# A change to a kernel

A Trainium2 kernel in raw Bass. Each change is traced through the code before it is run; then its result is given, and at the end why.

## The inputs

From the reference program:

~~~python
kernel_name = 'mk_gnn_resnorm_d1_gnn_r8_a9337d'
_drawn_inputs = setup_inputs
def setup_inputs(seed: int=0):
    np.random.seed(seed)
    _w = jnp.asarray
    def _rec_inputs():
        import jax
        import jax.numpy as jnp
        _gk = jax.random.key(seed)
        x = -0.000202 + 1 * jax.random.normal(jax.random.fold_in(_gk, 1), (12500, 64), jnp.float32)
        _s = jax.random.randint(jax.random.fold_in(_gk, 2), (100000,), 0, 12500, jnp.int32)
        _d = jax.random.randint(jax.random.fold_in(_gk, 3), (100000,), 0, 12500, jnp.int32)
        _loop = jnp.arange(12500, dtype=jnp.int32)
        src = jnp.concatenate([_s, _d, _loop])
        dst = jnp.concatenate([_d, _s, _loop])
        _o = jnp.argsort(dst, stable=True)
        src = src[_o]
        dst = dst[_o]
        edge_attr_16 = -5.3897e-05 + 0.999841 * jax.random.normal(jax.random.fold_in(_gk, 11), (212500, 16), jnp.float32)
        return (x, src, dst, edge_attr_16)
    x, src, dst, edge_attr_16 = _rec_inputs()
    def _L0_gnn_setup():
        import jax, jax.numpy as jnp
        import numpy as np
        N, E, D, ED, H, O = (12500, 200000, 64, 16, 64, 64)
        key = jax.random.key(seed)
        ks = jax.random.split(key, 8)
        fan_in = 2 * D + ED
        s = 1.0 / np.sqrt(fan_in)
        return {'x': jax.random.normal(ks[0], (N, D), dtype=jnp.float32), 'edge_attr': jax.random.normal(ks[1], (E, ED), dtype=jnp.float32), 'edge_index': jax.random.randint(ks[2], (2, E), 0, N, dtype=jnp.int32), 'W1': jax.random.normal(ks[3], (fan_in, H), dtype=jnp.float32) * s, 'b1': jnp.zeros((H,), dtype=jnp.float32), 'W2': jax.random.normal(ks[4], (2 * H + ED, H), dtype=jnp.float32) * s, 'b2': jnp.zeros((H,), dtype=jnp.float32), 'W3': jax.random.normal(ks[5], (2 * H + ED, O), dtype=jnp.float32) * s, 'b3': jnp.zeros((O,), dtype=jnp.float32)}
    _L0_gnn_all = _L0_gnn_setup()
    _L0_gnn_in = {k: v for k, v in _L0_gnn_all.items() if k in ('W1', 'b1', 'W2', 'b2', 'W3', 'b3')}
    del _L0_gnn_all
    return {'x': x, 'src': src, 'dst': dst, 'edge_attr_16': edge_attr_16, 'L0_gnn_W1': _L0_gnn_in['W1'], 'L0_gnn_b1': _L0_gnn_in['b1'], 'L0_gnn_W2': _L0_gnn_in['W2'], 'L0_gnn_b2': _L0_gnn_in['b2'], 'L0_gnn_W3': _L0_gnn_in['W3'], 'L0_gnn_b3': _L0_gnn_in['b3']}
def setup_inputs(seed=0):
    import zlib
    import numpy as np
    out = dict(_drawn_inputs(seed))
    spreads = {'L0_gnn_b1': (0.0, 0.1), 'L0_gnn_b2': (0.0, 0.577), 'L0_gnn_b3': (0.0, 0.8)}
    factors = {}
    for name, (base, spread) in spreads.items():
        noise = np.random.default_rng([zlib.crc32(name.encode()), seed]).standard_normal(out[name].shape)
        drawn = base * np.exp(spread * noise) if base else spread * noise
        out[name] = jnp.asarray(drawn.astype(out[name].dtype))
    for name, factor in factors.items():
        out[name] = (out[name] * factor).astype(out[name].dtype)
    return out
~~~

## The kernel

This version passes the check below. Parts that the changes do not touch are left out, as marked.

~~~python
import concourse.bass as bass
from concourse import mybir
from contextlib import ExitStack
def gnn_kernel(nc, x, src, dst, edge_attr, weights, out):
    fp32 = mybir.dt.float32
# ... lines 6 to 11 stand in the diff
    ACT = mybir.ActivationFunctionType
    X = mybir.AxisListType.X
    N, D = x.shape
    E, ED = edge_attr.shape
    P = nc.NUM_PARTITIONS
    LAYERS = len(weights)
    L = 125
    TILES = N // L
    T = 4
    B = T * L
    BATCHES = TILES // T
# ... lines 23 to 28 left out
    FAR = 125
    DENSE = B - FAR
    NEAR = 5
    GW = DENSE // NEAR
    BUILDS = DENSE // W
# ... lines 34 to 38 left out
    assert PIECES * SPAN == BATCHES and RUN * SPAN == L and PIECE * RUN == BUILDS
    COLUMNS = (TILES + 1) * DENSE
    BLOCK = -(-COLUMNS // 4) * 4
    PIECE_AT = [0, 16, 24, 32, 40]
# ... lines 43 to 48 stand in the diff
    PER_BATCH = NEAR + 1
    GROUPS = BATCHES * PER_BATCH
    GROUP_CHUNKS = GW // W
    GROUP = P * J
    FAR_GROUP = P * FJ
    STEPS = E // P
    TABLE = -(-(STEPS + 1) // 4) * 4
    TABLE_Q = TABLE // 4
    BANK = 512
    assert TABLE_Q <= BANK and COLS <= BANK and E % P and NEAR * GROUP_CHUNKS * W == DENSE
    PARTS = 3
# ... lines 60 to 62 left out
    DMA = 16
    LOWS = 5
    KEY_RING = 7
    RING = 4
    BUILD = 5
    AROWS = 3 * ED + 1
    OWN = D + AROWS
# ... lines 70 to 80 left out
    S = D + ED + 1
    rows_d = [nc.dram_tensor(f"rows_{n}", (BATCHES, L, T, D), fp32).ap() for n in range(1, LAYERS)]
    feats = [x] + [nc.dram_tensor(f"feats_{n}", (N, D), fp32).ap() for n in range(1, LAYERS)]
    counts = nc.dram_tensor("counts", (BATCHES, L, WORDS), bf16).ap()
    parts_d = [nc.dram_tensor(f"parts_{n}", (N, PARTS * D), bf16).ap() for n in range(LAYERS)]
    attr_sums = nc.dram_tensor("attr_sums", (BATCHES, AROWS, B), fp32).ap()
# ... lines 87 to 90 left out
    with ctx:
        def sb(name, shape, dt=fp32):
# ... lines 93 to 103 stand in the diff
        slots = second.bitcast(fp32).rearrange("p (b c) -> p b c", b=BATCHES)
        keys = slots[:, :, 0:BUILDS]
        lows = second.rearrange("p (b c) -> p b c", b=BATCHES)[:, :, 2 * BUILDS:3 * BUILDS]
        x_stage = slots[0:L, :, SLOT // 2 - T * D:SLOT // 2].rearrange("p b (t d) -> p b t d", d=D)
        assert 3 * BUILDS <= SLOT - 2 * T * D
        from_one = sb("from_one", [P, KEYS], fp16)
# ... lines 110 to 120 stand in the diff
        far_src = sb("far_src", [P, BATCHES, FJ], i32)
        far_dst = sb("far_dst", [P, BATCHES, FJ], i32)
        w_src = [sb(f"w_src{n}", [2 * D, D]) for n in range(LAYERS)]
        w_own = [sb(f"w_own{n}", [OWN, D]) for n in range(LAYERS)]
        acc_flat = sb("acc_sb", [P, B])
        acc_sb = acc_flat[:, :]
        own_sb = sb("own_sb", [OWN, 2, B])
        h_rows = sb("h_rows", [L, 2, T, D])
        node_rows = sb("node_rows", [L, 2, T, D])
# ... lines 130 to 135 left out
        var = sb("var", [L, T])
        std = sb("std", [L, T])
        rstd = sb("rstd", [L, T])
        eps = sb("eps", [P, 1])
# ... lines 140 to 147 left out
        def early(width, dt, rows=L):
            at = cursor[0]
# ... lines 150 to 163 left out
        table = sampled[0:1, 0:2 * TABLE].bitcast(i32)
# ... lines 165 to 170 left out
        ps = ctx.enter_context(nc.psum_tensor("ps", [P, 8, BANK], fp32))
        build = ps[:, 0:BUILD, :]
        def acc_ps(g, at=slice(0, DENSE)):
            return ps[:, 5 if g < BATCHES or g % 2 else 0, at]
# ... lines 175 to 207 left out
        parts_stored = [sem(f"parts_stored{n}") for n in range(LAYERS)]
        attr_landed = [sem(f"attr_landed{s}") for s in range(RING)]
# ... lines 210 to 223 left out
        keyed = sem("keyed")
        built = sem("built")
# ... lines 226 to 233 stand in the diff
        x_loaded = [sem(f"x_loaded{k}") for k in range(2)]
        turned = sem("turned")
# ... lines 236 to 238 left out
        parts_ready = sem("parts_ready")
        nodes_ready = sem("nodes_ready")
        nodes_stored = [sem(f"nodes_stored{k}") for k in range(2)]
        dve_step = sem("dve_step")
        var_ready = sem("var_ready")
        std_ready = sem("std_ready")
# ... lines 245 to 247 left out
        ALL = LAYERS * BATCHES
        LAST = (LAYERS - 1) * BATCHES
        def slow_buf(at, width, dt=fp32, rows=P):
# ... lines 251 to 306 left out
        def slow_sp(sp):
            sp.wait_ge(slow_cleared, 1)
            for layer, (w, b) in enumerate(weights):
# ... lines 310 to 326 left out
                with sp.Fori(0, TILES) as t:
# ... lines 328 to 333 left out
                    table = feats[layer + 1] if layer < LAYERS - 1 else out
# ... lines 335 to 425 left out
        def load_h(engine, g):
            layer, b = divmod(g, BATCHES)
            if g >= 2:
                engine.wait_ge(turned, g - 1)
            if layer:
                engine.wait_ge(nodes_stored[(g - BATCHES) % 2], ((g - BATCHES) // 2 + 1) * 2 * DMA)
            table = rows_d[layer - 1][b, :, :, :] if layer else x[b * B:(b + 1) * B, :].rearrange("(t p) d -> p t d", p=L)
            for r in range(2):
                rows = slice(ROWS[r], ROWS[r + 1])
                engine.dma_start(h_rows[rows, g % 2, :, :], table[rows, :, :]).then_inc(h_loaded[g % 2], DMA)
        def load_attr(engine, g):
            b = g % BATCHES
            engine.wait_ge(attr_stored[b % 2], (b // 2 + 1) * DMA)
            if g < BATCHES + 2:
                engine.wait_ge(attr_stored[g % 2], ((g - 2) // 2 + 1) * DMA)
            engine.wait_ge(conv_ready, g - 1)
            engine.dma_start(own_sb[D:OWN, g % 2, :], attr_sums[b, :, :]).then_inc(attr_loaded[g % 2], DMA)
        def load_x(engine, g):
            b = g - LAST
            if b >= 2:
                engine.wait_ge(nodes_ready, g - 1)
            table = x[b * B:(b + 1) * B, :].rearrange("(t p) d -> p t d", p=L)
            for r in range(2):
                rows = slice(ROWS[r], ROWS[r + 1])
                engine.dma_start(x_rows[rows, g % 2, :, :], table[rows, :, :]).then_inc(x_loaded[g % 2], DMA)
        def store_nodes(engine, g):
            layer, b = divmod(g, BATCHES)
            if layer < LAYERS - 1:
                table = rows_d[layer][b, :, :, :]
            else:
                table = out[b * B:(b + 1) * B, :].rearrange("(t p) d -> p t d", p=L)
            engine.wait_ge(nodes_ready, g + 1)
            for r in range(2):
                rows = slice(ROWS[r], ROWS[r + 1])
                engine.dma_start(table[rows, :, :], node_rows[rows, g % 2, :, :]).then_inc(nodes_stored[g % 2], DMA)
        def store_attr(engine, b):
            engine.wait_ge(attr_kept, b + 1)
            engine.dma_start(attr_sums[b, :, :], own_sb[D:OWN, b % 2, :]).then_inc(attr_stored[b % 2], DMA)
        def store_parts(engine, g):
            layer, b = divmod(g, BATCHES)
            engine.wait_ge(parts_ready, g + 1)
# ... lines 467 to 475 stand in the diff
        def landed_of(n):
            return sum(2 if m % PER_BATCH < NEAR else 1 for m in range(n % RING, n + 1, RING)) * DMA
        def masked_of(n):
            return n // PER_BATCH * NEAR + min(n % PER_BATCH + 1, NEAR)
        def far_masked_of(g):
# ... lines 481 to 486 stand in the diff
            every = dst[0:STEPS * P].rearrange("(k e) -> e k", e=P)
            with nc.allow_non_contiguous_dma("every P-th target"):
                sp.dma_start(table[:, 0:STEPS], every[0:1, :]).then_inc(table_loaded, DMA)
                sp.dma_start(table[:, STEPS:STEPS + 1], dst[STEPS * P:STEPS * P + 1].rearrange("(a e) -> a e", a=1)
# ... lines 491 to 494 left out
            for n, (w, b) in enumerate(weights):
                sp.dma_start(w_own[n][0:D, :], w[0:D, :]).then_inc(w_loaded, DMA)
                sp.dma_start(w_own[n][OWN - 1:OWN, :], b.rearrange("(a d) -> a d", a=1)).then_inc(w_loaded, DMA)
                for half in range(2):
# ... lines 499 to 517 stand in the diff
            x_table = parts_d[0].rearrange("(t p) c -> p t c", p=L)
            for half in range(2):
                rows = slice(ROWS[half], ROWS[half + 1])
                sp.dma_start(x_table[rows, :, :], parts[rows, 0, :, :, :].rearrange("p t a d -> p t (a d)")
                             ).then_inc(parts_stored[0], DMA)
# ... lines 523 to 536 left out
            def load_group(n):
                s = n % RING
                if n >= RING:
                    sp.wait_ge(attr_split, (n - RING + 1) * PARTS)
                    sp.wait_ge(masked, masked_of(n - RING))
# ... lines 542 to 560 left out
            for g in range(BATCHES):
                for k in range(PER_BATCH):
                    n = g * PER_BATCH + k + RING - 1
                    if n < GROUPS:
                        load_group(n)
                    if g >= 1:
                        if k == 0:
                            store_attr(sp, g - 1)
                        elif k == 3 and g + 1 < BATCHES:
# ... lines 570 to 585 stand in the diff
            worse = sp.value_load(bad[0:1, 0:1], min_val=0, max_val=1)
            with sp.If(worse > 0):
                slow_sp(sp)
        @block.gpsimd
        def _(pool):
            nc.gpsimd.iota(first_node[:, 0:LISTS].rearrange("p (i l) -> p i l", l=PIECE), pattern=[[SPAN * B, PIECES], [RUN * W, PIECE]],
                           base=0, channel_multiplier=W, allow_small_or_imprecise_dtypes=True).then_inc(consts_ready, 1)
            nc.gpsimd.iota(first_node[0:BATCHES, LISTS:LISTS + 1], pattern=[[0, 1]], base=DENSE, channel_multiplier=B,
# ... lines 594 to 615 left out
            def gather_rows(g, j):
                layer = g // BATCHES
                if j == 0:
# ... lines 619 to 625 stand in the diff
                    far_rows[:, g % 2, j, :], None, parts_d[layer],
# ... lines 627 to 633 stand in the diff
            def gather_batch(g):
                for j in range(FJ):
# ... lines 636 to 638 left out
            def split_attr(n):
                s, turn = n % RING, n % 2
# ... lines 641 to 645 left out
                into = [attr_parts[:, turn, 0:js, part * ED:(part + 1) * ED] for part in range(PARTS)]
                nc.gpsimd.tensor_copy(into[0], values).then_inc(attr_split, 1)
                pool.wait_ge(attr_split, n * PARTS + 1)
                nc.gpsimd.tensor_tensor(values, values, into[0], ALU.subtract).then_inc(attr_left, 1)
                pool.wait_ge(attr_left, n + 1)
                nc.gpsimd.tensor_copy(into[1], values).then_inc(attr_split, 1)
                pool.wait_ge(attr_split, n * PARTS + 2)
                nc.gpsimd.tensor_tensor(into[2], values, into[1], ALU.subtract).then_inc(attr_split, 1)
# ... lines 654 to 669 left out
        def _(act):
            act.wait_ge(table_spread, 1)
            nc.scalar.copy(table_rows.rearrange("p (q c) -> p q c", q=4), table_ps).then_inc(table_kept, 1)
# ... lines 673 to 683 left out
            def keep_counts(b, n):
# ... lines 685 to 687 left out
                if n == 0 and b >= 2:
                    act.wait_ge(counts_stored[b % 2], b // 2 * 2 * DMA)
                    act.wait_ge(applied, b - 1)
# ... lines 691 to 695 left out
            def store_counts(b):
                act.wait_ge(kept, (b + 1) * BUILDS)
                for r in range(2):
                    rows = slice(ROWS[r], ROWS[r + 1])
                    act.dma_start(counts[b, rows, :], block_words[rows, b % 2, 0:WORDS]
                                 ).then_inc(counts_stored[b % 2], DMA)
            def scale_rows(b):
                act.wait_ge(h_loaded[b % 2], (b // 2 + 1) * 2 * DMA)
                act.wait_ge(deg_kept, b + 1)
                for t in range(T):
                    n = b * T + t
                    last = nc.scalar.mul(h_rows[:, b % 2, t, :], h_rows[:, b % 2, t, :], deg[:, n:n + 1])
                last.then_inc(rows_scaled, 1)
            def make_rows(g):
                act.wait_ge(conv_taken, g + 1)
                if g >= 2:
                    act.wait_ge(nodes_stored[g % 2], g // 2 * 2 * DMA)
                for t in range(T):
                    n = g % BATCHES * T + t
                    last = nc.scalar.activation(node_rows[:, g % 2, t, :], z[:, t, :], ACT.Relu, scale=deg[:, n:n + 1])
                last.then_inc(nodes_ready, 1)
            for g in range(-1, BATCHES):
                for n in range(BUILDS):
                    if g == -1:
                        if n == 4:
                            act.wait_ge(x_left, 1)
                            nc.scalar.copy(x_part(1), x_stage).then_inc(x_mid, 1)
# ... lines 723 to 728 left out
                    if g >= 1 and n == 73:
                        make_rows(g - 1)
# ... lines 731 to 734 left out
            make_rows(BATCHES - 1)
            store_parts(act, BATCHES - 1)
# ... lines 737 to 761 stand in the diff
                slow_act(act)
        @block.vector
        def _(dve):
            steps = [0]
            def ordered(ins):
                ins.then_inc(dve_step, 1)
                steps[0] += 1
                dve.wait_ge(dve_step, steps[0])
# ... lines 770 to 783 left out
            nc.vector.tensor_copy(table_f[:, 0:STEPS + 1], table[:, 0:STEPS + 1]).then_inc(table_ready, 1)
            dve.wait_ge(table_kept, 1)
            def find_bases(lists, rows):
                for k in lists:
                    last = nc.vector.tensor_scalar(below[0:rows, :], table_rows[0:rows, :], first_node[0:rows, k:k + 1], 0.0,
                                                   ALU.is_lt, ALU.add, accum_out=coarse[0:rows, k:k + 1])
                    ordered(last)
                at = coarse[0:rows, lists[0]:lists[-1] + 1]
# ... lines 792 to 897 left out
            def make_far_masks(g, js=slice(0, FJ)):
                b = g % BATCHES
                if js.start == 0:
                    if g < BATCHES:
                        dve.wait_ge(far_dst_loaded[g % 2], (g // 2 + 1) * DMA)
                    if g >= 2:
                        dve.wait_ge(far_summed, g - 1)
                shape = [P, js.stop - js.start, FAR]
                nc.vector.scalar_tensor_tensor(
                    out=far_masks[:, g % 2, js, :],
                    in0=far_dst[:, b, js].rearrange("p (j a) -> p j a", a=1).to_broadcast(shape),
                    scalar=float(b * B + DENSE - 1),
                    in1=from_one[:, 0:FAR].rearrange("p (a n) -> p a n", a=1).to_broadcast(shape),
                    op0=ALU.subtract, op1=ALU.is_equal, saturate=False).then_inc(far_masked, 1)
            def keep_acc(g):
                dve.wait_ge(far_summed, g + 1)
                if g:
                    dve.wait_ge(conv_ready, g)
                nc.vector.tensor_copy(acc_sb, acc_ps(g, slice(0, B))).then_inc(acc_kept, 1)
# ... lines 917 to 924 left out
            def keep_h(g):
                dve.wait_ge(turned, g + 1)
                nc.vector.tensor_copy(own_sb[0:D, g % 2, :], turn_ps).then_inc(h_kept, 1)
# ... lines 928 to 936 left out
            def take_nodes(g):
                dve.wait_ge(conv_ready, g + 1)
                if g:
                    dve.wait_ge(parts_ready, g)
# ... lines 941 to 952 left out
            def node_lows(g):
                dve.wait_ge(dve_step, steps[0])
                nc.vector.tensor_tensor(high_of(g)[2], left[:, :, :], high_of(g)[1], ALU.subtract).then_inc(parts_ready, 1)
            def make_nodes(g):
                layer, b = divmod(g, BATCHES)
                dve.wait_ge(conv_ready, g + 1)
                if g:
                    dve.wait_ge(*((parts_ready, g) if g <= LAST else (nodes_ready, g)))
                if 1 <= g <= LAST:
                    dve.wait_ge(nodes_ready, g)
# ... lines 963 to 969 stand in the diff
                    ordered(nc.vector.tensor_copy(to[1], left[:, :, :]))
                    nc.vector.tensor_tensor(to[2], left[:, :, :], to[1], ALU.subtract).then_inc(parts_ready, 1)
                    return
                n = g - LAST
                dve.wait_ge(x_loaded[g % 2], (n // 2 + 1) * 2 * DMA)
                ordered(nc.vector.tensor_tensor(z[:, :, :], z[:, :, :], x_rows[:, g % 2, :, :], ALU.add))
                ordered(nc.vector.tensor_reduce(mean[:, :], z[:, :, :], axis=X, op=ALU.add))
                ordered(nc.vector.scalar_tensor_tensor(out=z[:, :, :], in0=per_node(mean[:, :]), scalar=-1.0 / D,
                                                       in1=z[:, :, :], op0=ALU.mult, op1=ALU.add))
                ordered(nc.vector.tensor_tensor(left[:, :, :], z[:, :, :], z[:, :, :], ALU.mult))
                nc.vector.tensor_reduce(var[:, :], left[:, :, :], axis=X, op=ALU.add).then_inc(var_ready, 1)
                dve.wait_ge(std_ready, n + 1)
                ordered(nc.vector.reciprocal(rstd[:, :], std[:, :]))
                dve.wait_ge(nodes_stored[g % 2], g // 2 * 2 * DMA)
                nc.vector.tensor_tensor(node_rows[:, g % 2, :, :], z[:, :, :], per_node(rstd[:, :]), ALU.mult
                                        ).then_inc(nodes_ready, 1)
# ... lines 986 to 1036 left out
            keep_acc(BATCHES - 1)
            keep_deg(BATCHES - 1)
            keep_h(BATCHES - 1)
            make_far_masks(BATCHES)
# ... lines 1041 to 1050 stand in the diff
                slow_dve(dve)
        @block.tensor
        def _(pe):
            pe.wait_ge(consts_ready, 6)
            pe.wait_ge(table_ready, 1)
            for q in range(4):
                last = nc.tensor.matmul(table_ps[:, q, :], ones_row[:, 0:L], table_f[:, q * TABLE_Q:(q + 1) * TABLE_Q],
                                        start=True, stop=True)
            last.then_inc(table_spread, 1)
            def turn_keys(i):
# ... lines 1061 to 1064 left out
                for which, of in enumerate((dst_w, src_w)):
                    made = of[:, lists, P:2 * P].bitcast(fp32)
                    for l in range(PIECE):
                        last = nc.tensor.transpose(ps[:, 6 + which, l * L:(l + 1) * L], made[:, l, :], ident[0:L, 0:L])
                    last.then_inc(keys_turned, 1)
            turn_keys(0)
            pe.wait_ge(w_loaded, (4 + PARTS) * LAYERS * DMA)
            def build_chunk(b, n):
                c = b * BUILDS + n
                pe.wait_ge(keyed, c + 1)
                if c >= BUILD:
                    pe.wait_ge(kept, c - BUILD + 1)
                else:
# ... lines 1078 to 1086 stand in the diff
                            pe.wait_ge(x_split, 1)
                            pe.wait_ge(keys_kept, 2 * PIECES)
                    elif b == 0:
# ... lines 1090 to 1107 stand in the diff
                if k < NEAR:
                    pe.wait_ge(masked, b * NEAR + k + 1)
                else:
                    pe.wait_ge(far_masked, far_masked_of(b))
                pe.wait_ge(attr_split, (group + 1) * PARTS)
# ... lines 1113 to 1115 left out
                js = J if k < NEAR else FJ
                at = slice(k * GW, (k + 1) * GW) if k < NEAR else slice(DENSE, B)
                mask = masks[:, group % 2, :, :] if k < NEAR else far_masks[:, b % 2, :, :]
                for j in range(js):
                    last = nc.tensor.matmul(attr_ps[:, at], attr_parts[:, group % 2, j, 0:AROWS], mask[:, j, :],
                                            start=(j == 0), stop=(j == js - 1))
                last.then_inc(attr_summed, 1)
            def sum_far(g):
                at = slice(DENSE, B)
                pe.wait_ge(far_masked, far_masked_of(g))
                pe.wait_ge(far_landed[g % 2], (g // 2 + 1) * FJ * DMA)
# ... lines 1127 to 1129 left out
                for j in range(FJ):
                    side = j % 2 * D
                    last = nc.tensor.matmul(acc_ps(g, at)[side:side + D, :], far_rows[:, g % 2, j, 2 * D:3 * D],
                                            far_masks[:, g % 2, j, :], start=False, stop=(j >= FJ - 2))
                last.then_inc(far_summed, 1)
            def turn_deg(b):
                pe.wait_ge(attr_kept, b + 1)
                if b:
                    pe.wait_ge(deg_kept, b)
                for t in range(T):
                    last = nc.tensor.matmul(deg_ps[:, t:t + 1], own_sb[D:OWN, b % 2, t * L:(t + 1) * L],
                                            ident[D:OWN, OWN - 1:OWN], start=True, stop=True)
                last.then_inc(deg_turned, 1)
            def turn_h(g):
# ... lines 1144 to 1148 left out
                for t in range(T):
                    last = nc.tensor.transpose(turn_ps[:, t * L:(t + 1) * L], h_rows[:, g % 2, t, :], ident[0:L, 0:L])
                last.then_inc(turned, 1)
            def conv(g, tiles):
                layer, b = divmod(g, BATCHES)
                if tiles[0] == 0:
                    pe.wait_ge(h_kept, g + 1)
                    pe.wait_ge(acc_kept, g + 1)
                    if layer:
                        pe.wait_ge(attr_loaded[g % 2], loads_of(g) * DMA)
                    else:
                        pe.wait_ge(attr_kept, g + 1)
                for t in tiles:
                    at = slice(t * L, (t + 1) * L)
                    nc.tensor.matmul(z_ps[:, t, :], acc_flat[:, at], w_src[layer][:, :], start=True, stop=False)
                    last = nc.tensor.matmul(z_ps[:, t, :], own_sb[:, g % 2, at], w_own[layer][:, :],
                                            start=False, stop=True)
                if tiles[-1] == T - 1:
                    last.then_inc(conv_ready, 1)
            for g in range(-1, BATCHES):
                for u in range(UNITS):
# ... lines 1170 to 1184 left out
                    if g >= 0:
                        last = apply_narrow(g, unit)
                        if u == UNITS - 1:
                            last.then_inc(applied, 1)
                        if u in SUM_AFTER:
                            sum_attr(g, SUM_AFTER.index(u))
                        if u == UNITS - 1:
                            sum_far(g)
                    if g >= 1:
                        if u == 0:
                            turn_deg(g - 1)
                        elif u == 2:
                            turn_h(g - 1)
                        elif 4 <= u < 4 + T:
# ... lines 1199 to 1213 stand in the diff
                    elif g % BATCHES == 1:
                        if q == 0:
# ... lines 1216 to 1230 left out
                if g == BATCHES:
                    pe.wait_ge(flags_ready, 1)
                    nc.tensor.transpose(flag_ps[:, 0:L], flag_rows[:, 0:1], ident[0:L, 0:L])
                    for n in range(2):
                        last = nc.tensor.matmul(flag_ps[:, L + n:L + n + 1], flag_rows[:, 1 + n:2 + n], ones[0:L, :],
                                                start=True, stop=True)
                    last.then_inc(flags_turned, 1)
# ... lines 1238 to 1256 left out
    out = nc.dram_tensor("out_0", inputs["x"].shape, _mybir.dt.float32, kind="ExternalOutput").ap()
# ... lines 1258 to 1261 left out
~~~

## The check

Each version is built for the chip and then run in the instruction-level simulator with its race detector on. The run must end, and the outputs must be finite and agree with the reference within bounds. A version can fail by a data race, a semaphore race, a deadlock, NaN or inf, wrong values, a read of memory that it has not written, or a refusal by the build. The simulator fills memory that was never written with NaN and refuses most reads of bytes that still belong to an earlier tile. The race detector takes semaphore waits and drains, with what follows from them, as order. Queue order serves between TensorE's matmuls and transposes, except in the row-tile case below; on another engine it does not order a compute instruction's write after an earlier compute instruction's read, whatever the distance. It also counts as data races, when nothing orders them, two engines on one PSUM bank and 32-partition quadrant, reads included; two matmuls from different row tiles of one tiling mode into one bank and quadrant; and two Pool instructions in which different Q7 cores both read or both write the same 16 partitions, the cores being counted from each operand's start partition. A wait on an engine's compute instruction covers its earlier compute instructions. Most reads of SBUF or PSUM bytes last written under another tensor's name are refused, padding included.

## Change 1, to the kernel above

~~~diff
--- before.py
+++ after.py
@@ -6,6 +6,7 @@
     bf16 = mybir.dt.bfloat16
     fp16 = mybir.dt.float16
     fp8 = mybir.dt.float8e4
+    fp32r = mybir.dt.float32r
     i32 = mybir.dt.int32
     u8 = mybir.dt.uint8
     ALU = mybir.AluOpType
@@ -43,6 +44,15 @@
     WORDS = TILES * DENSE // 2
     PAUSES = [0, 6, 12]
     QUARTERS = [0, 24, 50, 74, TILES]
+    HALF = TILES // 2
+    SLOTS = 3
+    WIDE = DENSE + 1
+    SPREAD_RING = 3
+    WHOLE = [0, 1, 4, 8, 10, 12, 15, 18, 19, 22]
+    SPLIT = [b for b in range(BATCHES) if b not in WHOLE]
+    UNITS_OF = [[b for b in SPLIT if QUARTERS[q] <= b * T < QUARTERS[q + 1]] for q in range(4)]
+    TILES_OF = [[t for t in range(QUARTERS[q], QUARTERS[q + 1]) if t // T in WHOLE] for q in range(4)]
+    assert all(b * T + T <= QUARTERS[q + 1] for q in range(4) for b in UNITS_OF[q])
     J = 11
     FJ = 18
     ROWS = [0, 112, L]
@@ -93,11 +103,38 @@
             return ctx.enter_context(nc.sbuf_tensor(name, shape, dt))
         def sem(name):
             return ctx.enter_context(nc.semaphore(name))
+        early_at = -(-nc.sbuf_base // 32) * 32
+        attr_stage = sb("attr_stage", [P, RING, FJ * ED])
+        is_low = sb("is_low", [P, 2, LOWS, L], bf16)
+        masks = sb("masks", [P, 2, J, GW], bf16)
+        attr_parts = sb("attr_parts", [P, 2, FJ, AROWS + 1], bf16)
+        dst_stage = sb("dst_stage", [P, RING, J], i32)
+        parts_at = -(-nc.sbuf_base // 32) * 32
         parts_flat = sb("parts", [P, 2 * TILES * PARTS * D], bf16)
         parts = parts_flat[:, :].rearrange("p (k t a d) -> p k t a d", k=2, t=TILES, a=PARTS)
+        HALVES = len(SPLIT) * T * 2 * D * 4
+        halves_at = parts_at + len(SPLIT) * T * PARTS * D * 2 - HALVES
+        assert halves_at % 32 == 0 and halves_at >= early_at + 4 * 768
+        halves = nc.alloc_sbuf_tensor_at("halves", [P, len(SPLIT), T, 2, D], fp32r, offset=halves_at)
+        staged = attr_stage[:, :, :].rearrange("p s c -> p (s c)")[:, 0:T * PARTS * D].bitcast(bf16).rearrange(
+            "p (k t a d) -> p k t a d", k=2, t=T, a=PARTS)
+        def whole_tile(layer, t):
+            return WHOLE.index(t // T) * T + len(SPLIT) * T + t % T if layer == LAYERS - 1 else t
+        blocks_at = -(-nc.sbuf_base // 32) * 32
         blocks_flat = sb("blocks", [P, 2 * BLOCK], fp8)
+        spread_at = -(-(blocks_at + HALF * DENSE) // 32) * 32
+        assert spread_at + SPREAD_RING * T * WIDE * 4 <= blocks_at + BLOCK
+        spread = nc.alloc_sbuf_tensor_at("spread", [P, SPREAD_RING, T, WIDE], fp32r, offset=spread_at)
+        def slot_at(n):
+            return [BLOCK, BLOCK + HALF * DENSE, 0][n % SLOTS]
+        def half_of(g, t):
+            return 2 * (g - BATCHES) + t // HALF
+        def counted(g, t, tiles=1):
+            at = slot_at(half_of(g, t)) + t % HALF * DENSE
+            return blocks_flat[0:L, at:at + tiles * DENSE].rearrange("p (t s) -> p t s", t=tiles)
         blocks = blocks_flat[:, :].rearrange("p (k c) -> p k c", k=2)[:, :, 0:COLUMNS].rearrange("p k (t s) -> p k t s", s=DENSE)
-        block_words = blocks_flat[:, :].bitcast(bf16).rearrange("p (k c) -> p k c", k=2)
+        block_flat_words = blocks_flat[:, :].bitcast(bf16)
+        block_words = block_flat_words.rearrange("p (k c) -> p k c", k=2)
         block_codes = blocks_flat[:, :].bitcast(u8).rearrange("p (k c) -> p k c", k=2)[:, :, TILES * DENSE:COLUMNS]
         SLOT = T * PARTS * D
         second = parts_flat[:, TILES * PARTS * D:2 * TILES * PARTS * D]
@@ -110,11 +147,6 @@
         ident = sb("ident", [P, P])
         is_key_flat = sb("is_key", [P, KEY_RING * (COLS + 1)], bf16)
         is_key = is_key_flat[:, :].rearrange("p (k c) -> p k c", k=KEY_RING)
-        is_low = sb("is_low", [P, 2, LOWS, L], bf16)
-        masks = sb("masks", [P, 2, J, GW], bf16)
-        attr_stage = sb("attr_stage", [P, RING, FJ * ED])
-        attr_parts = sb("attr_parts", [P, 2, FJ, AROWS + 1], bf16)
-        dst_stage = sb("dst_stage", [P, RING, J], i32)
         group_start = sb("group_start", [1, GROUPS], i32)
         far_rows = sb("far_rows", [P, 2, FJ, PARTS * D], bf16)
         far_masks = sb("far_masks", [P, 2, FJ, FAR], fp8)
@@ -226,8 +258,13 @@
         kept = sem("kept")
         counts_stored = [sem(f"counts_stored{k}") for k in range(2)]
         often_seen = sem("often_seen")
-        block_loaded = [[sem(f"block_loaded{k}_{q}") for q in range(4)] for k in range(2)]
-        block_used = [sem(f"block_used{q}") for q in range(4)]
+        block_loaded = [sem(f"block_loaded{k}") for k in range(SLOTS)]
+        act_spread = sem("act_spread")
+        dve_spread = sem("dve_spread")
+        spread_used = sem("spread_used")
+        spread_cleared = sem("spread_cleared")
+        staged_stored = [sem(f"staged_stored{k}") for k in range(2)]
+        block_used = sem("block_used")
         applied = sem("applied")
         acc_kept = sem("acc_kept")
         h_loaded = [sem(f"h_loaded{k}") for k in range(2)]
@@ -467,9 +504,15 @@
             table = parts_d[layer + 1][b * B:(b + 1) * B, :].rearrange("(t p) c -> p t c", p=L)
             for r in range(2):
                 rows = slice(ROWS[r], ROWS[r + 1])
-                engine.dma_start(table[rows, :, :],
-                                 parts[rows, (layer + 1) % 2, b * T:(b + 1) * T, :, :].rearrange("p t a d -> p t (a d)")
-                                 ).then_inc(parts_stored[layer + 1], DMA)
+                if layer + 1 == LAYERS - 1 and b in SPLIT:
+                    k = SPLIT.index(b) % 2
+                    engine.dma_start(table[rows, :, :], staged[rows, k, :, :, :].rearrange("p t a d -> p t (a d)")
+                                     ).then_inc(staged_stored[k], DMA)
+                else:
+                    t = whole_tile(layer + 1, b * T)
+                    engine.dma_start(table[rows, :, :],
+                                     parts[rows, (layer + 1) % 2, t:t + T, :, :].rearrange("p t a d -> p t (a d)")
+                                     ).then_inc(parts_stored[layer + 1], DMA)
         def start_of(engine, n):
             size = GROUP if n % PER_BATCH < NEAR else FAR_GROUP
             return engine.value_load(group_start[0:1, n:n + 1], min_val=0, max_val=E - size)
@@ -481,6 +524,9 @@
             return min(g + 1, BATCHES) * len(FAR_MASK_AT) + max(g + 1 - BATCHES, 0)
         def loads_of(g):
             return (g - BATCHES) // 2 + 1
+        def wait_half(engine, g, t):
+            n = half_of(g, t)
+            engine.wait_ge(block_loaded[n % SLOTS], (n // SLOTS + 1) * 2 * DMA)
         block = ctx.enter_context(nc.Block())
         @block.sync
         def _(sp):
@@ -499,19 +545,21 @@
                     sp.dma_start(w_src[n][half * D:(half + 1) * D, :], w[D:2 * D, :]).then_inc(w_loaded, DMA)
                 for part in range(PARTS):
                     sp.dma_start(w_own[n][D + part * ED:D + (part + 1) * ED, :], w[2 * D:2 * D + ED, :]).then_inc(w_loaded, DMA)
-            def load_block(g, q):
+            def load_block(g, half):
                 b = g % BATCHES
-                words = slice(QUARTERS[q] * DENSE // 2, QUARTERS[q + 1] * DENSE // 2)
-                if g >= BATCHES + 2:
-                    sp.wait_ge(block_used[q], g - BATCHES - 1)
+                n = 2 * (g - BATCHES) + half
+                words = slice(half * HALF * DENSE // 2, (half + 1) * HALF * DENSE // 2)
+                into = slice(slot_at(n) // 2, slot_at(n) // 2 + words.stop - words.start)
+                if n >= SLOTS:
+                    sp.wait_ge(block_used, n - SLOTS + 1)
                 else:
                     sp.wait_ge(applied, g - 1)
                     sp.wait_ge(counts_stored[g % 2], ((g - 2) // 2 + 1) * 2 * DMA)
                 sp.wait_ge(counts_stored[b % 2], (b // 2 + 1) * 2 * DMA)
                 for r in range(2):
                     rows = slice(ROWS[r], ROWS[r + 1])
-                    sp.dma_start(block_words[rows, g % 2, words], counts[b, rows, words]
-                                 ).then_inc(block_loaded[g % 2][q], DMA)
+                    sp.dma_start(block_flat_words[rows, into], counts[b, rows, words]
+                                 ).then_inc(block_loaded[n % SLOTS], DMA)
             for g in range(2):
                 load_h(sp, g)
             sp.wait_ge(x_split, 1)
@@ -570,16 +618,16 @@
                             load_h(sp, g + 1)
                             load_far(g + 1)
                     if k == PER_BATCH - RING and g == BATCHES - 1:
-                        for q in range(4):
-                            load_block(BATCHES, q)
+                        for half in range(2):
+                            load_block(BATCHES, half)
                 if g >= 1:
                     store_parts(sp, g - 1)
                     store_nodes(sp, g - 1)
             load_h(sp, BATCHES)
             load_attr(sp, BATCHES)
             for g in range(BATCHES + 1, ALL):
-                for q in range(4):
-                    load_block(g, q)
+                for half in range(2):
+                    load_block(g, half)
             for k in range(2):
                 sp.wait_ge(nodes_stored[k], (ALL + 1 - k) // 2 * 2 * DMA)
             sp.wait_ge(bad_ready, 1)
@@ -619,7 +667,11 @@
                     if layer == 0:
                         pool.wait_ge(far_src_loaded[g % 2], (g // 2 + 1) * DMA)
                     if g % BATCHES <= 1:
-                        pool.wait_ge(parts_stored[layer], (2 * BATCHES if layer else 2) * DMA)
+                        stores = 1 if layer == 0 else BATCHES if layer < LAYERS - 1 else len(WHOLE)
+                        pool.wait_ge(parts_stored[layer], stores * 2 * DMA)
+                        if layer == LAYERS - 1:
+                            pool.wait_ge(staged_stored[0], (len(SPLIT) + 1) // 2 * 2 * DMA)
+                            pool.wait_ge(staged_stored[1], len(SPLIT) // 2 * 2 * DMA)
                     if g >= 2:
                         pool.wait_ge(far_summed, g - 1)
                 nc.gpsimd.indirect_dma_start(
@@ -627,7 +679,7 @@
                     bass.IndirectOffsetOnAxis(ap=far_src[:, g % BATCHES, j:j + 1], axis=0)).then_inc(far_landed[g % 2], DMA)
             rests = [0]
             def rest():
-                nc.gpsimd.tensor_scalar(attr_stage[:, 3, 0:256], attr_stage[:, 1, 0:256], 1.0, None, ALU.mult
+                nc.gpsimd.tensor_scalar(attr_stage[:, 3, 32:288], attr_stage[:, 3, 32:288], 1.0, None, ALU.mult
                                         ).then_inc(rested, 1)
                 rests[0] += 1
                 pool.wait_ge(rested, rests[0])
@@ -737,25 +789,70 @@
             store_nodes(act, BATCHES - 1)
             load_h(act, BATCHES + 1)
             load_attr(act, BATCHES + 1)
-            for g in range(BATCHES, ALL):
+            def spread_act(g, units):
+                for i in units:
+                    if not LAST <= g < ALL:
+                        break
+                    u = (g - LAST) * len(SPLIT) + i
+                    t = SPLIT[i] * T
+                    if i == 0 or SPLIT[i - 2] * T // HALF != t // HALF:
+                        wait_half(act, g, t)
+                    if u >= SPREAD_RING:
+                        act.wait_ge(spread_used, u - SPREAD_RING + 1)
+                    else:
+                        act.wait_ge(spread_cleared, 1)
+                    nc.scalar.copy(spread[0:L, u % SPREAD_RING, :, 0:DENSE], counted(g, t, T)).then_inc(act_spread, 1)
+            def keep_acc(g):
                 act.wait_ge(far_summed, g + 1)
                 act.wait_ge(conv_ready, g)
                 nc.scalar.copy(acc_sb, acc_ps(g, slice(0, B))).then_inc(acc_kept, 1)
+            def keep_h(g):
                 act.wait_ge(turned, g + 1)
                 nc.scalar.copy(own_sb[0:D, g % 2, :], turn_ps).then_inc(h_kept, 1)
+            def make_std(g):
+                act.wait_ge(var_ready, g - LAST + 1)
+                nc.scalar.activation(std[:, :], var[:, :], ACT.Sqrt, bias=eps[0:L, 0:1],
+                                     scale=1.0 / D).then_inc(std_ready, 1)
+            for g in range(BATCHES, LAST):
+                keep_acc(g)
+                if g == LAST - 1:
+                    spread_act(LAST, [0, 2])
+                keep_h(g)
+                load_h(act, g + 2)
+                load_attr(act, g + 2)
+                make_rows(g)
+                store_parts(act, g)
+                store_nodes(act, g)
+                if g + 2 >= LAST:
+                    load_x(act, g + 2)
+            spread_act(LAST, [4, 6, 8, 10, 12, 14])
+            spread_act(LAST + 1, [0, 2])
+            for g in range(LAST, ALL):
+                if g == LAST:
+                    spread_act(g + 1, [4, 6, 8])
+                keep_acc(g)
+                if g > LAST:
+                    spread_act(g + 1, [4])
+                keep_h(g)
                 if g + 2 < ALL:
                     load_h(act, g + 2)
+                if g > LAST:
+                    spread_act(g + 1, [6, 8])
+                spread_act(g + 1, [10])
+                if g == LAST:
+                    spread_act(g + 1, [12, 14])
+                    spread_act(g + 2, [0])
+                if g + 2 < ALL:
                     load_attr(act, g + 2)
-                if g >= LAST:
-                    act.wait_ge(var_ready, g - LAST + 1)
-                    nc.scalar.activation(std[:, :], var[:, :], ACT.Sqrt, bias=eps[0:L, 0:1],
-                                         scale=1.0 / D).then_inc(std_ready, 1)
-                if g < LAST:
-                    make_rows(g)
-                    store_parts(act, g)
+                if g > LAST:
+                    spread_act(g + 1, [12])
+                make_std(g)
+                if g > LAST:
+                    spread_act(g + 1, [14])
                 store_nodes(act, g)
-                if LAST <= g + 2 < ALL:
+                if g + 2 < ALL:
                     load_x(act, g + 2)
+                spread_act(g + 2, [2] if g == LAST else [0, 2])
             act.wait_ge(bad_ready, 1)
             worse = act.value_load(bad[0:1, 0:1], min_val=0, max_val=1)
             with act.If(worse > 0):
@@ -963,7 +1060,17 @@
                 nc.vector.tensor_copy(z[:, :, :], z_ps).then_inc(conv_taken, 1)
                 dve.wait_ge(conv_taken, g + 1)
                 if layer < LAYERS - 1:
-                    to = [parts[0:L, (layer + 1) % 2, b * T:(b + 1) * T, k, :] for k in range(PARTS)]
+                    if layer + 1 == LAYERS - 1 and b in SPLIT:
+                        n = SPLIT.index(b)
+                        if n >= 2:
+                            dve.wait_ge(staged_stored[n % 2], n // 2 * 2 * DMA)
+                        high, low = (halves[0:L, n, :, k, :] for k in range(2))
+                        ordered(nc.vector.tensor_scalar(high, z[:, :, :], 0.0, None, ALU.max))
+                        nc.vector.scalar_tensor_tensor(out=low, in0=z[:, :, :], scalar=0.0, in1=high, op0=ALU.max, op1=ALU.subtract)
+                        to = [staged[0:L, n % 2, :, k, :] for k in range(PARTS)]
+                    else:
+                        t = whole_tile(layer + 1, b * T)
+                        to = [parts[0:L, (layer + 1) % 2, t:t + T, k, :] for k in range(PARTS)]
                     ordered(nc.vector.tensor_scalar(to[0], z[:, :, :], 0.0, None, ALU.max))
                     ordered(nc.vector.scalar_tensor_tensor(out=left[:, :, :], in0=z[:, :, :], scalar=0.0, in1=to[0],
                                                            op0=ALU.max, op1=ALU.subtract))
@@ -1041,10 +1148,40 @@
             make_nodes(BATCHES - 1)
             find_bad()
             make_far_masks(BATCHES + 1)
-            for g in range(BATCHES, ALL):
+            def spread_dve(g, units):
+                for i in units:
+                    if not LAST <= g < ALL:
+                        break
+                    u = (g - LAST) * len(SPLIT) + i
+                    t = SPLIT[i] * T
+                    if i == 1 or SPLIT[i - 2] * T // HALF != t // HALF:
+                        wait_half(dve, g, t)
+                    if u >= SPREAD_RING:
+                        dve.wait_ge(spread_used, u - SPREAD_RING + 1)
+                    else:
+                        dve.wait_ge(spread_cleared, 1)
+                    nc.vector.tensor_copy(spread[0:L, u % SPREAD_RING, :, 0:DENSE], counted(g, t, T)).then_inc(dve_spread, 1)
+            dve.wait_ge(applied, BATCHES)
+            dve.wait_ge(counts_stored[0], (BATCHES + 1) // 2 * 2 * DMA)
+            nc.vector.memset(spread[:, :, :, DENSE:WIDE].bitcast(fp32), 0.0).then_inc(spread_cleared, 1)
+            for g in range(BATCHES, LAST - 1):
+                make_far_masks(g + 2)
+                make_nodes(g)
+            spread_dve(LAST, [1])
+            make_far_masks(LAST + 1)
+            make_nodes(LAST - 1)
+            spread_dve(LAST, [3, 5, 7, 9, 11, 13])
+            spread_dve(LAST + 1, [1])
+            for g in range(LAST, ALL):
+                spread_dve(g + 1, [3, 5, 7] if g == LAST else [3])
                 if g + 2 < ALL:
                     make_far_masks(g + 2)
+                spread_dve(g + 1, [9, 11, 13] if g == LAST else [5, 7, 9, 11, 13])
+                if g == LAST:
+                    spread_dve(g + 2, [1])
                 make_nodes(g)
+                if g > LAST:
+                    spread_dve(g + 2, [1])
             dve.wait_ge(bad_ready, 1)
             worse = dve.value_load(bad[0:1, 0:1], min_val=0, max_val=1)
             with dve.If(worse > 0):
@@ -1078,9 +1215,9 @@
                     pe.wait_ge(table_kept, 1)
                 nc.tensor.matmul(build[0:L, c % BUILD, 0:COLS], is_low[:, c // LOWS % 2, c % LOWS, :],
                                  is_key[:, c % KEY_RING, 0:COLS], start=True, stop=True).then_inc(built, 1)
-            def apply_wide(g, t):
+            def apply_start(g):
                 layer, b = divmod(g, BATCHES)
-                if t == 0:
+                if True:
                     if layer == 0:
                         pe.wait_ge(kept, (b + 1) * BUILDS)
                         if b == 0:
@@ -1090,18 +1227,45 @@
                         pe.wait_ge(parts_ready, g - 1)
                     if g >= 1:
                         pe.wait_ge(acc_kept, g if g <= BATCHES else g - 1)
+            def apply_wide(g, t):
+                layer, b = divmod(g, BATCHES)
+                if t == 0 and layer < LAYERS - 1:
+                    apply_start(g)
                 if layer and b == 0 and t == TILES - T:
                     pe.wait_ge(parts_ready, g)
-                if layer and t in QUARTERS:
-                    pe.wait_ge(block_loaded[g % 2][QUARTERS.index(t)], loads_of(g) * 2 * DMA)
-                nc.tensor.matmul(acc_ps(g), parts[0:L, layer % 2, t, 0:2, :].rearrange("p k d -> p (k d)"),
-                                 blocks[0:L, g % 2, t, :], start=(t == 0), stop=False)
-            def apply_narrow(g, tiles):
+                if layer and t % HALF == 0:
+                    wait_half(pe, g, t)
+                if layer:
+                    moving = counted(g, t).rearrange("p a s -> p (a s)")
+                else:
+                    moving = blocks[0:L, g % 2, t, :]
+                nc.tensor.matmul(acc_ps(g), parts[0:L, layer % 2, whole_tile(layer, t), 0:2, :].rearrange("p k d -> p (k d)"),
+                                 moving, start=(t == 0 and layer < LAYERS - 1), stop=False)
+            def apply_split(g, i):
+                b = SPLIT[i]
+                u = (g - LAST) * len(SPLIT) + i
+                if i == 0:
+                    apply_start(g)
+                if g == LAST and b == BATCHES - 1:
+                    pe.wait_ge(parts_ready, g)
+                if i % 2:
+                    pe.wait_ge(dve_spread, (g - LAST) * (len(SPLIT) // 2) + i // 2 + 1)
+                else:
+                    pe.wait_ge(act_spread, (g - LAST) * ((len(SPLIT) + 1) // 2) + i // 2 + 1)
+                for j in range(T):
+                    last = nc.tensor.matmul(acc_ps(g, slice(0, WIDE)), halves[0:L, i, j, :, :].rearrange("p k d -> p (k d)"),
+                                            spread[0:L, u % SPREAD_RING, j, :], start=(i == 0 and j == 0), stop=False)
+                last.then_inc(spread_used, 1)
+            def apply_narrow(g, tiles, finals=TILES - 2):
                 layer = g // BATCHES
                 for t in tiles:
                     side = t % 2 * D
-                    last = nc.tensor.matmul(acc_ps(g)[side:side + D, :], parts[0:L, layer % 2, t, 2, :],
-                                            blocks[0:L, g % 2, t, :], start=False, stop=(t >= TILES - 2))
+                    if layer:
+                        moving = counted(g, t).rearrange("p a s -> p (a s)")
+                    else:
+                        moving = blocks[0:L, g % 2, t, :]
+                    last = nc.tensor.matmul(acc_ps(g)[side:side + D, :], parts[0:L, layer % 2, whole_tile(layer, t), 2, :],
+                                            moving, start=False, stop=(t >= finals))
                 return last
             def sum_attr(b, k):
                 group = b * PER_BATCH + k
@@ -1199,15 +1363,25 @@
                             conv(g - 1, [u - 4])
             for g in range(BATCHES, ALL):
                 for q in range(4):
-                    tiles = range(QUARTERS[q], QUARTERS[q + 1])
-                    for t in tiles:
-                        apply_wide(g, t)
-                        if g == BATCHES and t == 8:
-                            turn_deg(g - 1)
+                    if g >= LAST:
+                        tiles, units = TILES_OF[q], UNITS_OF[q]
+                        for i, b in enumerate(units):
+                            apply_split(g, SPLIT.index(b))
+                            for t in tiles[i * len(tiles) // len(units):(i + 1) * len(tiles) // len(units)]:
+                                if t == tiles[0] and q % 2 == 0:
+                                    wait_half(pe, g, t)
+                                apply_wide(g, t)
+                    else:
+                        tiles = range(QUARTERS[q], QUARTERS[q + 1])
+                        for t in tiles:
+                            apply_wide(g, t)
+                            if g == BATCHES and t == 8:
+                                turn_deg(g - 1)
                     if g % BATCHES == 0 and q == 0:
                         turn_h(g - 1)
-                    last = apply_narrow(g, tiles)
-                    last.then_inc(block_used[q], 1)
+                    last = apply_narrow(g, tiles, max(TILES_OF[3]) - 1 if g >= LAST else TILES - 2)
+                    if q % 2:
+                        last.then_inc(block_used, 1)
                     if g % BATCHES == 0:
                         if q == 0:
                             conv(g - 1, range(T))
~~~

### Trace

1. The diff in order.
 - Constants: HALF, SLOTS, WIDE, WHOLE/SPLIT and their quarter lists.
 - SBUF: five early buffers move ahead of `parts`. `halves` overlays them, `spread` overlays `blocks`, and `staged` views `attr_stage`.
 - Semaphores: `block_loaded` per slot, a single `block_used`, and new spread and staged ones.
 - `store_parts`, `wait_half` and `load_block` by halves.
 - Pool: new gather waits, and `rest` moves to slot 3.
 - ACT: spread copies placed through the last layer.
 - DVE: halves, staged, a memset and spread copies.
 - PE: `apply_split`, and counts in half slots.

2. Sizes. TILES=100, DENSE=375, BATCHES=25, LAST=50, ALL=75 and BLOCK=37876. WHOLE has 10 batches. SPLIT is 2,3,5,6,7,9,11,13,14,16,17,20,21,23,24, or 15 batches. Units per quarter are i=0-2, 3-6, 7-10 and 11-14; whole tiles are 12, 10, 8 and 10. Batch 12 (tiles 48-51) crosses the half and is whole, so no unit straddles slots.

3. Does `halves` hit live bytes? It is 60·128·4=30720 B, starting at parts_at+23040−30720 = parts_at−7680. The padded early buffers are 4608+2528+3328+3616+192=14272, so halves starts 6592 past `attr_stage`'s start, above the staged 3072. It covers the tail of `is_low`, then `masks`, `attr_parts`, `dst_stage` and parts tiles 0-59 of k=0. `whole_tile` gives 60..99, so whole tiles lie beyond. The first write is at g=27, after `conv_ready` 28. PE issues that after every layer-0 build, `sum_attr` and apply, each behind its own producers' waits. The layer-0 table store reached PE through `parts_stored[0]`, the gather and `far_landed`. No live reader remains.

4. Is `staged` safe? Two stages are 768 floats, ending inside slot 2 (each slot is 288). The new `rest` touches only slot 3, 32:288. Far groups n=11, 23, ... fill slot 3 to 288 columns. The old `rest` overwrote slot 3, so it could not have run while that slot still staged attributes; the bytes are written by then. DVE waits `staged_stored[n % 2], n // 2 * 2 * DMA`: n=2 waits 32, n=14 waits 224, exactly the earlier stores in that stage. Pool waits 10·32, 8·32 and 7·32, matching 10 whole, 8 even and 7 odd stores. Closed.

5. Block slots. They start at 37876, 56626 and 0; the middle one ends at 75376, inside the second buffer. `spread` begins 18752 past the blocks start and ends at 36800. Loads n=0,1 wait applied 24 and 12 stores of odd count batches; n=2 waits applied 25 and 13 even stores. Those are the earlier users of the two buffers. Load n≥3 waits `block_used` n−2, which increments after the narrow pass of quarters 1 and 3. Before that, PE has taken every unit of the half, so the ACT and DVE copies from the slot have finished. A later load cannot feed a pending `wait_half` either, because `act_spread`/`dve_spread` lead into that increment.

6. Do ACT and DVE each wait for both halves? ACT takes even i: waits at 0 and at 8 (11→14 crosses). DVE takes odd i: waits at 1 and at 7 (9→13 crosses). Yes. Copies u≥3 wait `spread_used` u−2. The first three wait `spread_cleared`, which follows applied 25 and 13 even count stores. PE's thresholds are 8 per pass for ACT and 7 for DVE. ACT's order is 0,2,4..14 for 50; 0,2 then 4..14 for 51; 0,2 then 4..14 for 52. DVE's is 1,3..13 likewise. Counts agree.

7. Column 375. The memset zeroes it on all rows and all three slots. A 376-wide matmul therefore adds zero to the first far column. The single start among the unit and whole-tile matmuls is unit i=0, j=0, ahead of every whole tile, and it covers all four quadrants. By the Trainium skill's PSUM page, that clears the bank's bits there. Later `sum_far` begins with a start of its own (j=0), which overwrites column 375 like the other far columns. Narrow stops fall at tiles 90 and 91, one per side.

8. Numerics. `high` is relu(z) in fp32r, and `low` is relu(z)−high with `high` ordered first. Their 128 columns land on the two 64-row halves, and `w_src` holds the weights twice, so conv sums them. Whole tiles keep three bf16 parts. No unit is dropped or doubled: 60+40 tiles.

9. Can pass 50 deadlock? PE needs i=0,1,2 before turn_h(49) and conv(49). ACT issues 0 and 2 between keep_acc(49) and keep_h(49). DVE issues 1 after make_nodes(48), before make_nodes(49). `apply_start` asks acc_kept 49 and at most parts_ready 49, both earlier. Unit 14 waits parts_ready 50, and DVE makes nodes 49 before units 3..13. No cycle.

10. Pass 51. ACT puts 4,6,8 before keep_acc(50); u=23 needs spread_used 21, so PE must reach i=5 without acc_kept 51. DVE's unit 9 follows make_far_masks(52), which needs far_summed 51, so sum_far(50) must come before i=9. These fit if sum_far, turn and conv of pass 50 sit around the end of quarter 1; those PE lines are left out. The ACT lists single out g == LAST, in keeping with the separate `elif g % BATCHES == 1` branch.

11. Pass 52 on. keep_acc(51) comes first; unit 6 follows keep_h(51) and unit 12 follows load_attr with conv_ready 52. Unit 14 follows make_std(51), whose make_nodes follows DVE unit 13, needing only i=10. On printed lines this closes if turn and conv come in the first quarters. DVE's unit 1 of pass 53 needs i=13 of 52, and it follows make_nodes(51), so nothing circles. In z_ps, conv(51) needs acc_kept 52, after ACT's wait on var_ready, after DVE's copy.

12. Operand legality. Both matmul operands are fp32r, with 128 stationary and 376 moving columns, all in SBUF. The memset goes through an fp32 view; the Trainium skill does not say whether the build objects. Overlays replace growth.

13. Weighing. No certain fault appears. The riskiest new access is the spread ring over old block bytes, closed by `spread_used`, `spread_cleared` and the applied wait. The remaining doubt is a deadlock in pass 51 on left-out PE lines, and then a build refusal of an fp32r operand. The forecast is a pass.

Verdict before the run: it passes the check (chance of passing: 77 in 100).

### Result

The version passed the check. It also gave the right result on a Trainium2 chip.

## Why change 1 passed

A near version failed with a data race:

~~~text
RaceCondition: Single-core race (core 0)
WRITE(out_0) without proper synchronization with prior op WRITE(out_0) that updates nodes_stored0 to 816, but this WRITE only waited on nodes_stored0 >= 800. Both are SDMA packets (numbered per (queue, engine) ring, over the whole run, in the order their producers registered them): prior is packets on HWDGE queue of Activation (qActDynamicHW) engines 0,1,2,3,4,5,6,7,8,9,10,11,12,13,14,15 (#240 on engine 0); current is packets on HWDGE queue of Activation (qActDynamicHW) engines 0,1,2,3,4,5,6,7,8,9,10,11,12,13,14,15 (#244 on engine 0): same ring (engine 0), but no packet from #240 up to (not in [cut]
[cut]
~~~

From that version to this one:

~~~diff
--- before.py
+++ after.py
@@ -854,10 +854,4 @@
                     load_x(act, g + 2)
                 spread_act(g + 2, [2] if g == LAST else [0, 2])
-                if g < LAST:
-                    make_rows(g)
-                    store_parts(act, g)
-                store_nodes(act, g)
-                if LAST <= g + 2 < ALL:
-                    load_x(act, g + 2)
             act.wait_ge(bad_ready, 1)
             worse = act.value_load(bad[0:1, 0:1], min_val=0, max_val=1)
~~~

On this change, ACT's loop over the layers after the first is rewritten: the old common loop over `range(BATCHES, ALL)` becomes one over `range(BATCHES, LAST)` and one over `range(LAST, ALL)`. The place shown to break is the store of `out`. In the final layer `store_nodes(act, g)` must run once per g.

In the near version the old tail still stood after the last `spread_act`, with a second `store_nodes(act, g)` and `load_x(act, g + 2)`; its `if g < LAST` branch is dead there. For g=50 the even semaphore already holds 25 stores, 25·32 = 800. The first copy's first half raises it to 816, as the message says. The second copy waits only `nodes_ready` 51. That inherits `dve.wait_ge(nodes_stored[g % 2], g // 2 * 2 * DMA)`, 800, from `make_nodes`. So the pair is likely the two copies' first halves, writing the same rows of `out_0`.

The rule comes from the message and the Trainium skill's DMA page: two DMAs on one queue that write the same rows are not ordered by the queue, and a wait on the completion semaphore orders them. This version issues one store per g, so every batch of `out` is written once. The reuse of `node_rows` keeps the 800-type wait, and SP's closing wait of 38·32 = 1216 equals the 38 even stores.

The trace in hindsight. The forecast was right. The recounted figures hold: `halves` at 6592 of 14272 bytes, `spread` from 18752 to 36800, 8 and 7 units a pass, and u=23 needing `spread_used` 21.

Step 6 with steps 9 to 11 decided it by tracing the ring order and the absence of a cycle. Steps 10 and 11 rested on left-out PE lines for `sum_far`, turn and conv; the pass settles that doubt for the simulator and the given chip run. It also settles step 12's fp32r build doubt.

The trace never counted the `store_nodes` and `load_x` calls per g in the new ACT loops, which is where the near version failed.

To carry over. When a loop is split or rewritten on one engine, count how often each DMA store is issued per trip: a repeated store to the same DRAM rows, with no wait on the first one's completion before it, races even on one queue, and its increments upset the counts that later waits use.
